# A change to a kernel

A Trainium2 kernel in raw Bass. Each change is traced through the code before it is run; then its result is given, and at the end why.

## The inputs

From the reference program:

~~~python
kernel_name = 'mk_cond_resid_d4_seqx_r2_b9a6c9'
~~~

The reference program's inputs, by name, type and shape:

~~~text
x: float32 [128, 128, 2048]
cond_128: float32 [128, 128]
fside_S_0: float32 [128]
L0_cond_weight: float32 [128, 32, 9]
L0_cond_c_weight: float32 [128, 128]
L1_cond_W0: float32 [128, 128]
L1_cond_b0: float32 [128]
L1_cond_W1: float32 [128, 128]
L1_cond_b1: float32 [128]
L1_cond_W2: float32 [128, 8]
L1_cond_b2: float32 [8]
L1_cond_weight: float32 [8, 128, 128, 1]
L1_cond_bias_k: float32 [8, 128]
L2_cond_W0: float32 [128, 128]
L2_cond_b0: float32 [128]
L2_cond_W1: float32 [128, 128]
L2_cond_b1: float32 [128]
L2_cond_W2: float32 [128, 8]
L2_cond_b2: float32 [8]
L2_cond_weight: float32 [8, 128, 128, 1]
L2_cond_bias_k: float32 [8, 128]
L3_cond_weight: float32 [128, 32, 9]
L3_cond_c_weight: float32 [128, 128]
~~~

## The kernel

This version passes the check below. Lines that stand in the diff are not repeated here, as marked.

~~~python
import concourse.bass as bass
from concourse import mybir
from contextlib import ExitStack
def cond_resid_kernel(nc: bass.Bass, a, out):
    f32, f32r = mybir.dt.float32, mybir.dt.float32r
    ALU, ACT, AX = mybir.AluOpType, mybir.ActivationFunctionType, mybir.AxisListType
    B, C, L = a["x"].shape
    GROUP = a["W0"].shape[0]
    TAPS = a["W0"].shape[1] // C
# ... lines 10 to 53 stand in the diff
        m_pair = sb("m_pair", [C, 2, C], f32r)
        m_saved = nc.dram_tensor("m_saved", [ODD, C, 2, C], f32).ap()
# ... lines 56 to 72 stand in the diff
        total = [sb(f"total{l}", [B, 1]) for l in range(2)]
# ... lines 74 to 94 stand in the diff
        small_loaded = sem("small_operands_loaded")
# ... lines 96 to 108 stand in the diff
        h2_ready = sem("hidden2_in_sbuf")
        score_done = sem("scores_in_psum")
        top_ready = sem("score_maximum_negated")
        exp_ready = sem("exponentials_ready")
        share_ready = sem("one_over_their_sum")
        att_ready = sem("attention_ready")
        diag_ready = sem("attention_on_diagonal")
        att_t_done = sem("attention_transposed_in_psum")
        att_t_ready = sem("attention_transposed_in_sbuf")
        mix_done = sem("mix_half_in_psum")
        mix_copied = sem("mix_half_in_sbuf")
        bias_l_done = sem("layer_bias_in_psum")
# ... lines 121 to 144 stand in the diff
        m_done = sem("middle_matrix_in_psum")
        m_ready = sem("middle_matrix_in_sbuf")
# ... lines 147 to 166 stand in the diff
        def halves(tile, half):
            return tile[:, half * PH // 2:(half + 1) * PH // 2, :]
        block = ctx.enter_context(nc.Block())
# ... lines 170 to 182 stand in the diff
            def spread_m(b, slot):
                sp.wait_ge(m_stored, DMA * (b + 1))
                for q in range(PH):
# ... lines 186 to 303 stand in the diff
                act.dma_start(expert[l][:, :, :], a[f"e{l}"].rearrange("k r c -> r k c")
                              ).then_inc(experts_loaded, DMA)
            act.wait_ge(small_loaded, DMA)
            for l in range(2):
# ... lines 308 to 314 stand in the diff
                                     ).then_inc(h2_ready, 1)
            for l in range(2):
                act.wait_ge(top_ready, l + 1)
                nc.scalar.activation(att[l][:, :], early[2 + l][0:B, 0:K], ACT.Exp, bias=top[l][:, :],
                                     accum_out=total[l][:, :]).then_inc(exp_ready, 1)
            for l in range(2):
                for n in range(2):
                    act.wait_ge(mix_done, 2 * l + n + 1)
                    nc.scalar.copy(mix[l][:, :, :].rearrange("p b k -> p (b k)")[:, n * N:(n + 1) * N],
                                   early[2 + n]).then_inc(mix_copied, 1)
            act.wait_ge(bias_l_done, 2)
# ... lines 326 to 385 stand in the diff
                        if k == 0:
                            wait(dve, m_done, b)
                        else:
                            dve.wait_ge(mix_ready[l], K * b + k)
                        nc.vector.scalar_tensor_tensor(mixed[l][:, :], expert[l][:, k, :],
                                                       mix[l][:, b, k:k + 1],
                                                       ident[:, :] if k == 0 else mixed[l][:, :],
# ... lines 393 to 453 stand in the diff
                for h in range(2):
                    ks = slice(h * K // 2, (h + 1) * K // 2)
                    nc.vector.tensor_tensor(vec_part[:, :, ks], mix[l][:, :, ks],
# ... lines 457 to 463 stand in the diff
                nc.vector.tensor_tensor(to[:, :], to[:, :], bias_l[:, l, :], ALU.add
                                        ).then_inc(vec_summed, 1)
# ... lines 466 to 549 stand in the diff
                for g in range(G):
                    for part, x in ((0, x1_hi), (0, x1_lo), (1, x1_hi)):
                        for q in range(PH):
                            mm = nc.tensor.matmul(tile[:, q, :], m_rows[rows_of(q), slot, g, part, :],
# ... lines 554 to 567 stand in the diff
                nc.tensor.matmul(early[l][:, 0:B], w0[l][:, :], cond_t[:, :], start=True, stop=True
                                 ).then_inc(h1_done, 1)
            for l in range(2):
                nc.tensor.matmul(early[2 + l][:, 0:B], cw[l][:, :], cond_t[:, :], start=True, stop=True
                                 ).then_inc(ctx_done, 1)
            for l in range(2):
                pe.wait_ge(h1_ready, l + 1)
                nc.tensor.matmul(early[l][:, 0:B], w1[l][:, :], h1[l][:, :], start=True, stop=True
                                 ).then_inc(h2_done, 1)
            pe.wait_ge(ident_ready, 1)
            pe.wait_ge(rows_loaded, 2 * DMA)
            pe.wait_ge(ctx_ready, 2)
            for l in range(2):
                pe.wait_ge(h2_ready, l + 1)
# ... lines 582 to 593 stand in the diff
                                    ).then_inc(att_t_done, 1)
            pe.wait_ge(exp_ready, 2)
            for l in range(2):
                pe.wait_ge(diag_ready, l + 1)
# ... lines 598 to 606 stand in the diff
                                 start=True, stop=True).then_inc(bias_l_done, 1)
            def expert_vectors(l):
                w, vector = ((expert_t, bias1), (expert[1], carried))[l]
                for k in range(K):
                    mm = nc.tensor.matmul(vec_ps[:, k // (K // 2), k % (K // 2) * B:][:, 0:B],
                                          w[:, k, :], vector[:, :], start=True, stop=True)
                mm.then_inc(vec_done, 1)
            pe.wait_ge(bias4_all, 1)
            pe.wait_ge(bias_l_ready, 1)
            pe.wait_ge(expert_t_loaded, DMA)
            expert_vectors(0)
            pe.wait_ge(mix_copied, 4)
            middle_matrix(0, banks[1])
            middle(0, 0, banks[0])
# ... lines 621 to 646 stand in the diff
    from concourse.bass_utils import run_bass_kernel_spmd
    def grouped(w):
        out_c, in_c, k = w.shape
        return w.reshape(out_c // in_c, in_c, in_c, k).transpose(2, 3, 0, 1).reshape(in_c, -1)
    v = {n: np.asarray(x) for n, x in inputs.items()}
    laid = {
        "x": v["x"],
        "W0": grouped(v["L0_cond_weight"]), "W1": grouped(v["L3_cond_weight"]),
        "e0": v["L1_cond_weight"][..., 0], "e1": v["L2_cond_weight"][..., 0].transpose(0, 2, 1),
        "e0_t": v["L1_cond_weight"][..., 0].transpose(0, 2, 1),
    }
    middle = [f"L{l + 1}_cond_" for l in range(2)]
    laid["small"] = np.concatenate(
        [v["cond_128"].T, v["fside_S_0"][:, None], *(v[n + "W0"] for n in middle),
         *(v[n + "W1"] for n in middle), v["L0_cond_c_weight"].T, v["L3_cond_c_weight"].T,
         *(v[n + "W2"] for n in middle), *(v[n + "b0"][:, None] for n in middle),
         *(v[n + "b1"][:, None] for n in middle)], axis=1)
    laid["b2"] = np.stack([v[n + "b2"] for n in middle])[None]
    laid["bias_k"] = np.stack([v[n + "bias_k"] for n in middle], axis=1)
    nc = bacc.Bacc("TRN2", target_bir_lowering=False, num_devices=1)
    arrays, args = {}, {}
    for name, x in laid.items():
        x = np.ascontiguousarray(x)
        arrays[f"in_{name}"] = x
        args[name] = nc.dram_tensor(f"in_{name}", x.shape, mybir.dt.from_np(x.dtype),
                                    kind="ExternalInput").ap()
    out = nc.dram_tensor("out", v["x"].shape, mybir.dt.from_np(v["x"].dtype),
                         kind="ExternalOutput").ap()
    cond_resid_kernel(nc, args, out)
    return run_bass_kernel_spmd(nc, [arrays], core_ids=[0]).results[0]["out"]
~~~

## The check

Each version is built for the chip and then run in the instruction-level simulator with its race detector on. The run must end, and the outputs must be finite and agree with the reference within bounds. A version can fail by a data race, a semaphore race, a deadlock, NaN or inf, wrong values, a read of memory that it has not written, or a refusal by the build. The simulator fills memory that was never written with NaN and refuses most reads of bytes that still belong to an earlier tile.

## Change 1, to the kernel above

~~~diff
--- before.py
+++ after.py
@@ -10,44 +10,26 @@
     G = C // GROUP
     PH = C // GROUP
     N = L // PH
-    BLK = (PH + TAPS - 1) // PH
-    HALO = BLK // 2
-    STRIPS = PH * BLK
+    EDGE = TAPS // 2
     K = a["e0"].shape[0]
     DMA = 16
     ODD = 2
-    out_rows = out.rearrange("b (g c) l -> b c g l", g=G)
-    def of_group(g):
-        return slice(g, G * (GROUP - 1) + g + 1, G)
     def rows_of(n):
         return slice(GROUP * n, GROUP * (n + 1))
-    def by_channel(columns):
-        return columns.rearrange("p (g c) -> p c g", g=G)
     ctx = ExitStack()
     with ctx:
         def sb(name, shape, dt=f32):
             return ctx.enter_context(nc.sbuf_tensor(name, shape, dt))
         def sem(name):
             return ctx.enter_context(nc.semaphore(name))
-        x_in = sb("x_in", [C, ODD, L])
-        x_hi = sb("x_hi", [C, PH // 2, N + 2 * HALO, 2], f32r)
-        x_lo = sb("x_lo", [C, PH // 2, N + 2 * HALO, 2], f32r)
+        x_in = sb("x_in", [C, ODD, L + 2 * EDGE])
         x1_hi = sb("x1_hi", [C, G, N], f32r)
         x1_lo = sb("x1_lo", [C, G, N], f32r)
-        x3_ch = sb("x3_ch", [C, PH, N])
-        x3_ph = sb("x3_ph", [C, G, N])
-        x3_hi = sb("x3_hi", [C, G, N + 2 * HALO], f32r)
-        x3_lo = sb("x3_lo", [C, G, N + 2 * HALO], f32r)
-        x4_ph = sb("x4_ph", [C, G, N])
-        x4_ch = sb("x4_ch", [C, PH, N])
-        x_out = sb("x_out", [C, ODD, L])
-        taps0 = sb("taps0", [C, TAPS, GROUP])
-        w0_hi = sb("w0_hi", [C, STRIPS, PH, GROUP], f32r)
-        w0_lo = sb("w0_lo", [C, STRIPS, PH, GROUP], f32r)
-        band = x_out[:, 1, 0:STRIPS * C].rearrange("r (j g o) -> r j g o", j=STRIPS, g=G)
-        w1_hi = sb("w1_hi", [C, BLK, G, C], f32r)
-        w1_lo = sb("w1_lo", [C, BLK, G, C], f32r)
+        x3 = sb("x3", [C, L + 2 * EDGE])
+        x4 = sb("x4", [C, ODD, G, N])
+        taps = [sb(f"taps{l}", [C, TAPS, G, GROUP]) for l in range(2)]
         expert = [sb(f"expert{l}", [C, K, C]) for l in range(2)]
+        expert_t = sb("expert_t", [C, K, C])
         mix = [sb(f"mix{l}", [C, B, K]) for l in range(2)]
         mixed = [sb(f"mixed{l}", [C, C]) for l in range(2)]
         m_t = sb("m_t", [C, C])
@@ -56,17 +38,18 @@
         m_rows = sb("m_rows", [C, ODD, G, 2, C], f32r)
         bias1 = sb("bias1", [C, B])
         bias_l = sb("bias_l", [C, 2, B])
-        bias4 = sb("bias4", [C, B])
         bias4_ch = sb("bias4_ch", [C, B])
+        bias4_g = sb("bias4_g", [C, G, B])
+        bias4 = sb("bias4", [C, G, B])
         bias3 = sb("bias3", [C, B])
-        bias3_ch = sb("bias3_ch", [C, B])
         carried = sb("carried", [C, B])
-        bias3_now = sb("bias3_now", [C, 1])
-        bias4_now = sb("bias4_now", [C, 1])
+        bias3_now = sb("bias3_now", [C, ODD])
+        bias4_now = sb("bias4_now", [C, ODD, G])
         ident = sb("ident", [C, C])
         ones = sb("ones", [C, C])
-        turn = sb("turn", [C, C])
         in_rank = sb("in_rank", [C, GROUP])
+        in_group = sb("in_group", [C, G])
+        spread = sb("spread", [C, PH, GROUP])
         b2 = sb("b2", [1, 2, K])
         bias_k = sb("bias_k", [K, 2, C])
         top = [sb(f"top{l}", [B, 1]) for l in range(2)]
@@ -74,21 +57,16 @@
         share = [sb(f"share{l}", [B, 1]) for l in range(2)]
         att = [sb(f"att{l}", [B, K]) for l in range(2)]
         att_t = sb("att_t", [K, 2, B])
-        att_diag = [t[0:B, :, :].rearrange("p g n -> p (g n)")[:, 0:B * K] for t in (x4_ph, x4_ch)]
-        expert_t = x3_ph[:, :, :].rearrange("p g n -> p (g n)")[:, 0:K * C].rearrange(
-            "p (k c) -> p k c", k=K)
-        vec_part = x3_ch[:, :, :].rearrange("p q n -> p (q n)")[:, 0:B * K].rearrange(
-            "p (b k) -> p b k", k=K)
-        spare = x3_ph[:, G // 2:, :].rearrange("p g n -> p (g n)")
-        small = spare[:, 0:a["small"].shape[1]]
+        att_diag = [sb(f"att_diag{l}", [B, B, K]) for l in range(2)]
+        vec_part = sb("vec_part", [C, B, K])
+        small = sb("small", list(a["small"].shape))
         columns = iter(range(small.shape[1]))
         def take(width):
             first = [next(columns) for _ in range(width)][0]
             return small[:, first:first + width]
         cond_t, side = take(B), take(1)
         w0, w1, cw, w2, b0, b1 = ([take(width) for l in range(2)] for width in (C, C, C, K, 1, 1))
-        spare = x3_ch[:, PH // 2:, :].rearrange("p q n -> p (q n)")
-        h1, h2 = ([spare[:, (2 * n + l) * B:(2 * n + l + 1) * B] for l in range(2)] for n in range(2))
+        h1, h2 = ([sb(f"h{n}_{l}", [C, B]) for l in range(2)] for n in (1, 2))
         banks = [ctx.enter_context(nc.psum_tensor(f"banks{n}", [C, PH, N], f32)) for n in range(2)]
         early = [banks[1][:, n, :] for n in range(PH)]
         vec_ps = banks[1][:, 0:2, 0:K // 2 * B]
@@ -96,13 +74,11 @@
         rows_loaded = sem("b2_and_bias_k_loaded")
         experts_loaded = sem("experts_loaded")
         expert_t_loaded = sem("transposed_experts_loaded")
-        taps0_loaded = sem("conv1_taps_loaded")
-        taps1_placed = sem("conv4_taps_placed")
-        zeroed = sem("ident_ones_halos_filled")
-        strips_zeroed = sem("conv1_weights_zeroed")
+        taps_loaded = [sem(f"taps{l}_loaded") for l in range(2)]
+        zeroed = sem("ident_ones_edges_filled")
         ident_ready = sem("identity_ready")
-        rank_ready = sem("row_in_group_mask_ready")
-        turn_ready = sem("channel_order_matrix_ready")
+        masks_ready = sem("rank_group_and_spread_masks_ready")
+        taps_ready = sem("taps_with_residual")
         h1_done = sem("hidden1_in_psum")
         h1_ready = sem("hidden1_in_sbuf")
         h2_done = sem("hidden2_in_psum")
@@ -121,24 +97,14 @@
         bias_l_ready = sem("layer_bias_in_sbuf")
         ctx_done = sem("context_in_psum")
         ctx_ready = sem("context_bias_in_sbuf")
-        bias4_done = sem("bias4_by_row_in_psum")
-        bias4_all = sem("bias4_by_row_in_sbuf")
+        bias4_g_ready = sem("bias4_by_group_ready")
+        bias4_done = sem("bias4_by_segment_row_in_psum")
+        bias4_all = sem("bias4_by_segment_row_in_sbuf")
         vec_done = sem("expert_vectors_in_psum")
         vec_weighted = sem("expert_vectors_weighted")
         vec_summed = sem("expert_vectors_summed")
-        bias3_done = sem("x3_bias_by_row_in_psum")
-        bias3_all = sem("x3_bias_by_row_in_sbuf")
-        taps0_ready = sem("conv1_taps_with_residual")
-        w0_hi_ready = sem("conv1_weights_high")
-        w0_lo_ready = sem("conv1_weights_low")
-        band_zeroed = sem("band_zeroed")
-        band_ready = sem("band_with_residual")
-        w1_hi_ready = sem("conv4_weights_high")
-        w1_lo_ready = sem("conv4_weights_low")
         x_loaded = [sem(f"x_loaded{n}") for n in range(ODD)]
-        x_hi_ready = sem("x_high_ready")
-        x_lo_ready = sem("x_low_ready")
-        conv1_done = sem("conv1_group_done")
+        conv1_done = sem("conv1_done")
         x1_high = sem("x1_half_high_ready")
         x1_split = sem("x1_half_split")
         mix_ready = [sem(f"mixed_matrix{l}_term_added") for l in range(2)]
@@ -147,20 +113,15 @@
         m_high = sem("middle_matrix_high_ready")
         m_split = sem("middle_matrix_split")
         m_stored = sem("middle_matrix_in_dram")
-        m_spread = sem("middle_matrix_spread_to_phase_rows")
+        m_spread = sem("middle_matrix_spread_to_segment_rows")
         bias3_ready = sem("x3_bias_ready")
-        mid_done = sem("middle_phase_done")
+        mid_done = sem("middle_done")
         x3_ready = sem("x3_half_evacuated")
-        x3_moved = [sem(f"x3_group{g}_moved_to_phase_rows") for g in range(G)]
-        x3_high = sem("x3_group_high_ready")
-        x3_split = sem("x3_group_split")
-        bias4_ready = sem("bias4_ready")
-        conv4_done = sem("conv4_group_done")
+        bias4_ready = sem("x4_bias_ready")
+        conv4_done = sem("conv4_done")
         x4_ready = sem("x4_half_evacuated")
-        x4_moved = sem("x4_moved_to_channel_rows")
-        x_joined = sem("x_out_half_joined")
         x_stored = [sem(f"x_stored{n}") for n in range(ODD)]
-        ALL_ZEROED = 2 + 4 * 2
+        ALL_ZEROED = 2 + 2 * ODD + 2
         def wait(eng, s, value):
             if not (isinstance(value, int) and value <= 0):
                 eng.wait_ge(s, value)
@@ -170,13 +131,8 @@
         @block.sync
         def _(sp):
             def load(b, slot):
-                wait(sp, x_lo_ready, b - 1)
-                sp.dma_start(x_in[:, slot, :], a["x"][b, :, :]).then_inc(x_loaded[slot], DMA)
-            def move_x3(b):
-                sp.wait_ge(x3_ready, 2 * b + 2)
-                for g in range(G):
-                    sp.dma_start(x3_ph[:, g, :], x3_ch[of_group(g), :, :]
-                                 ).then_inc(x3_moved[g], DMA)
+                wait(sp, conv1_done, b - 1)
+                sp.dma_start(x_in[:, slot, EDGE:L + EDGE], a["x"][b, :, :]).then_inc(x_loaded[slot], DMA)
             def save_m(b, slot):
                 sp.wait_ge(m_split, b + 1)
                 sp.dma_start(m_saved[slot, :, :, :], m_pair[:, :, :].bitcast(f32)).then_inc(m_stored, DMA)
@@ -186,118 +142,82 @@
                     sp.dma_start(m_rows[rows_of(q), slot, :, :, :].bitcast(f32),
                                  m_saved[slot, :, :, :].rearrange("(g c) t o -> c g t o", g=G)
                                  ).then_inc(m_spread, DMA)
-            def move_x4(b, half):
-                sp.wait_ge(x4_ready, 2 * b + half + 1)
-                for g in range(half * G // 2, (half + 1) * G // 2):
-                    sp.dma_start(x4_ch[of_group(g), :, :], x4_ph[:, g, :]
-                                 ).then_inc(x4_moved, DMA)
             def store(b, slot):
-                sp.wait_ge(x_joined, 2 * b + 2)
-                sp.dma_start(out_rows[b, :, :, :], x_out[:, slot, :]).then_inc(x_stored[slot], DMA)
-            def step(b, slot, first=False, load_next=True, last=False):
-                if not (first and slot == 0):
-                    move_x3(b - 1)
-                if load_next:
-                    load(b + 2, slot)
-                if not first:
+                sp.wait_ge(x4_ready, 2 * b + 2)
+                rows = out[b, :, :].rearrange("(g o) (p n) -> p o g n", g=G, p=PH)
+                for p in range(PH):
+                    sp.dma_start(rows[p], x4[rows_of(p), slot, :, :]).then_inc(x_stored[slot], DMA)
+            def step(b, slot, early=B, load_next=True, last=False):
+                if early >= 2:
                     store(b - 2, slot)
                 if not last:
                     save_m(b + 1, 1 - slot)
-                if not (first and slot == 0):
-                    move_x4(b - 1, 0)
+                if load_next:
+                    load(b + 2, slot)
                 if not last:
                     spread_m(b + 1, 1 - slot)
-                if not (first and slot == 0):
-                    move_x4(b - 1, 1)
             load(0, 0)
-            taps = a["W0"].rearrange("c (k g o) -> c k g o", k=TAPS, g=G)
-            for g in range(G):
-                sp.dma_start(taps0[rows_of(g), :, :], taps[:, :, g, :]).then_inc(taps0_loaded, DMA)
-            sp.dma_start(expert_t, a["e0_t"].rearrange("k r c -> r k c")).then_inc(expert_t_loaded, DMA)
-            load(1, 1)
-            sp.wait_ge(band_zeroed, 1)
-            taps = a["W1"].rearrange("c (k g o) -> c k g o", k=TAPS, g=G)
-            for p in range(PH):
-                rows, first = slice(p, PH * (GROUP - 1) + p + 1, PH), PH - 1 - p
-                sp.dma_start(band[rows, first:first + TAPS, :, :], taps).then_inc(taps1_placed, DMA)
+            for l in range(2):
+                for g in range(G):
+                    sp.dma_start(taps[l][rows_of(g), :, :, :],
+                                 a[f"W{l}"].rearrange("c (k g o) -> c k g o", k=TAPS, g=G)
+                                 ).then_inc(taps_loaded[l], DMA)
+                if l == 0:
+                    sp.dma_start(expert_t[:, :, :], a["e0_t"].rearrange("k r c -> r k c")
+                                 ).then_inc(expert_t_loaded, DMA)
+                    load(1, 1)
             save_m(0, 0)
             spread_m(0, 0)
             for b in range(ODD):
-                step(b, b, first=True)
+                step(b, b, early=b)
             with sp.Fori(1, B // ODD - 1) as i:
                 for odd in range(ODD):
                     step(ODD * i + odd, odd)
             for b in range(B - ODD, B):
                 step(b, b % ODD, load_next=False, last=(b == B - 1))
-            move_x3(B - 1)
-            store(B - 2, 0)
-            for half in range(2):
-                move_x4(B - 1, half)
-            store(B - 1, 1)
+            for b in range(B - ODD, B):
+                store(b, b % ODD)
             for slot in range(ODD):
-                sp.wait_ge(x_stored[slot], DMA * B // ODD)
+                sp.wait_ge(x_stored[slot], DMA * PH * B // ODD)
         @block.gpsimd
         def _(pool):
             pool.memset(ident[:, :], 0.0).then_inc(zeroed, 1)
             pool.memset(ones[:, :], 1.0).then_inc(zeroed, 1)
-            for h in (x_hi, x_lo):
-                for edge in (h[:, :, 0:HALO, :], h[:, :, N + HALO:N + 2 * HALO, :]):
-                    pool.memset(edge.bitcast(f32), 0.0).then_inc(zeroed, 1)
-            for h in (x3_hi, x3_lo):
-                for edge in (h[:, :, 0:HALO], h[:, :, N + HALO:N + 2 * HALO]):
-                    pool.memset(edge.bitcast(f32), 0.0).then_inc(zeroed, 1)
+            for row in (x_in[:, 0, :], x_in[:, 1, :], x3[:, :]):
+                for edge in (row[:, 0:EDGE], row[:, L + EDGE:L + 2 * EDGE]):
+                    pool.memset(edge, 0.0).then_inc(zeroed, 1)
             pool.wait_ge(zeroed, ALL_ZEROED)
             pool.affine_select(out=ident[:, :], in_=ident[:, :], compare_op=ALU.not_equal, fill=1.0,
                                base=0, pattern=[[-1, C]], channel_multiplier=1
                                ).then_inc(ident_ready, 1)
-            for w in (w0_hi, w0_lo):
-                pool.memset(w[:, :, :, :].bitcast(f32), 0.0).then_inc(strips_zeroed, 1)
-            pool.memset(band[:, :, :, :], 0.0).then_inc(band_zeroed, 1)
         @block.scalar
         def _(act):
-            def high_x(b, slot, turn):
-                act.wait_ge(x_loaded[slot], DMA * (turn + 1))
-                wait(act, conv1_done, G * b)
-                nc.scalar.copy(x_hi[:, :, HALO:N + HALO, :],
-                               x_in[:, slot, :].rearrange("c (n h i) -> c h n i", h=PH // 2, i=2)
-                               ).then_inc(x_hi_ready, 1)
-            def high_x1(b, tile, half):
-                if half == 0:
-                    wait(act, mid_done, PH * b)
-                act.wait_ge(conv1_done, G * b + (half + 1) * G // 2)
-                nc.scalar.copy(halves(x1_hi, half), halves(tile, half)).then_inc(x1_high, 1)
-            def join(b, slot, turn, half):
-                if half == 0:
-                    act.wait_ge(x4_moved, DMA * G * (b + 1))
-                    wait(act, x_stored[slot], DMA * turn)
-                    act.wait_ge(bias4_ready, b + 1)
-                nc.scalar.activation(halves(x_out[:, slot, :].rearrange("c (n p) -> c p n", p=PH), half),
-                                     halves(x4_ch, half), ACT.Identity, bias=bias4_now[:, :]
-                                     ).then_inc(x_joined, 1)
-            def evacuate_x4(b, tile, half):
-                if half == 0:
-                    wait(act, x4_moved, DMA * G * b)
-                act.wait_ge(conv4_done, G * b + (half + 1) * G // 2)
-                nc.scalar.copy(halves(x4_ph, half), halves(tile, half)).then_inc(x4_ready, 1)
-            def evacuate_x3(b, tile):
+            def high_x1(b, tile):
+                act.wait_ge(conv1_done, b + 1)
+                for half in range(2):
+                    nc.scalar.copy(halves(x1_hi, half), halves(tile, half)).then_inc(x1_high, 1)
+            def evacuate_x4(b, slot, turn, tile):
+                wait(act, x_stored[slot], DMA * PH * turn)
+                act.wait_ge(bias4_ready, b + 1)
+                act.wait_ge(conv4_done, b + 1)
+                for g in range(G // 2):
+                    done = nc.scalar.activation(x4[:, slot, g, :], tile[:, g, :], ACT.Identity,
+                                                bias=bias4_now[:, slot, g:g + 1])
+                done.then_inc(x4_ready, 1)
+            def evacuate_x3(b, slot, tile):
                 act.wait_ge(bias3_ready, b + 1)
-                act.wait_ge(mid_done, PH * (b + 1))
+                act.wait_ge(mid_done, b + 1)
                 for half in range(2):
-                    nc.scalar.activation(halves(x3_ch, half), halves(tile, half), ACT.Identity,
-                                         bias=bias3_now[:, :]).then_inc(x3_ready, 1)
-            def step(b, slot, turn, first=False, last=False):
-                if not first:
-                    for half in range(2):
-                        join(b - 2, slot, turn - 1, half)
-                for half in range(2):
-                    high_x1(b, banks[slot], half)
-                if not last:
-                    high_x(b + 1, 1 - slot, turn + slot)
-                if not (first and slot == 0):
-                    for half in range(2):
-                        evacuate_x4(b - 1, banks[1 - slot], half)
-                evacuate_x3(b, banks[slot])
-            act.dma_start(small, a["small"]).then_inc(small_loaded, DMA)
+                    columns = x3[:, EDGE:L + EDGE].rearrange("c (p n) -> c p n", p=PH)
+                    nc.scalar.activation(halves(columns, half), halves(tile, half), ACT.Identity,
+                                         bias=bias3_now[:, slot:slot + 1]).then_inc(x3_ready, 1)
+            def step(b, slot, turn, early=B):
+                if early >= 1:
+                    evacuate_x3(b - 1, 1 - slot, banks[1 - slot])
+                high_x1(b, banks[slot])
+                if early >= 1:
+                    evacuate_x4(b - 1, 1 - slot, turn - 1 + slot, banks[1 - slot])
+            act.dma_start(small[:, :], a["small"]).then_inc(small_loaded, DMA)
             act.dma_start(b2[:, :, :], a["b2"]).then_inc(rows_loaded, DMA)
             act.dma_start(bias_k[:, :, :], a["bias_k"]).then_inc(rows_loaded, DMA)
             for l in range(2):
@@ -308,7 +228,6 @@
                 act.wait_ge(h1_done, l + 1)
                 nc.scalar.activation(h1[l][:, :], early[l][:, 0:B], ACT.Gelu, bias=b0[l][:, :]
                                      ).then_inc(h1_ready, 1)
-            high_x(0, 0, 0)
             for l in range(2):
                 act.wait_ge(h2_done, l + 1)
                 nc.scalar.activation(h2[l][:, :], early[l][:, 0:B], ACT.Gelu, bias=b1[l][:, :]
@@ -326,60 +245,71 @@
             nc.scalar.copy(bias_l[:, :, :].rearrange("p l b -> p (l b)"), early[1][:, 2 * B:4 * B]
                            ).then_inc(bias_l_ready, 1)
             act.wait_ge(bias4_done, 1)
-            nc.scalar.copy(bias4_ch[:, :], early[0][:, 0:B]).then_inc(bias4_all, 1)
+            nc.scalar.copy(bias4[:, :, :].rearrange("p g b -> p (g b)"), early[0]).then_inc(bias4_all, 1)
             for b in range(2 * ODD):
-                step(b, b % ODD, b // ODD, first=(b < ODD))
-            with act.Fori(2, B // ODD - 1) as i:
+                step(b, b % ODD, b // ODD, early=b)
+            with act.Fori(2, B // ODD) as i:
                 for odd in range(ODD):
                     step(ODD * i + odd, odd, i)
-            for b in range(B - ODD, B):
-                step(b, b % ODD, b // ODD, last=(b == B - 1))
-            for half in range(2):
-                join(B - 2, 0, B // ODD - 1, half)
-            for half in range(2):
-                evacuate_x4(B - 1, banks[0], half)
-            for half in range(2):
-                join(B - 1, 1, B // ODD - 1, half)
+            evacuate_x3(B - 1, 1, banks[1])
+            evacuate_x4(B - 1, 1, B // ODD - 1, banks[1])
         @block.vector
         def _(dve):
             dve.wait_ge(ident_ready, 1)
             nc.vector.tensor_reduce(in_rank[:, :], ident[:, :].rearrange("p (g c) -> p c g", g=G),
-                                    AX.X, ALU.add).then_inc(rank_ready, 1)
-            nc.vector.tensor_copy(turn[:, :].rearrange("p (c g) -> p c g", g=G), by_channel(ident[:, :])
-                                  ).then_inc(turn_ready, 1)
+                                    AX.X, ALU.add).then_inc(masks_ready, 1)
+            nc.vector.tensor_reduce(in_group[:, :], ident[:, :].rearrange("p (g c) -> p g c", g=G),
+                                    AX.X, ALU.add).then_inc(masks_ready, 1)
+            dve.wait_ge(masks_ready, 2)
+            nc.vector.tensor_copy(spread[:, :, :], in_rank[:, :].unsqueeze(1).broadcast_to([C, PH, GROUP])
+                                  ).then_inc(masks_ready, 1)
+            def add_residual(l):
+                dve.wait_ge(taps_loaded[l], DMA * G)
+                centre = taps[l][:, EDGE, :, :]
+                nc.vector.tensor_tensor(centre, centre,
+                                        in_rank[:, :].unsqueeze(1).broadcast_to([C, G, GROUP]), ALU.add
+                                        ).then_inc(taps_ready, 1)
+            add_residual(0)
             dve.wait_ge(small_loaded, DMA)
-            for l, to in enumerate((bias1, bias4)):
+            for l, to in enumerate((bias1, bias4_ch)):
                 dve.wait_ge(ctx_done, l + 1)
                 nc.vector.tensor_scalar(to[:, :], early[2 + l][:, 0:B], side[:, :], None, ALU.add
                                         ).then_inc(ctx_ready, 1)
-            dve.wait_ge(taps0_loaded, DMA * G)
-            dve.wait_ge(rank_ready, 1)
-            nc.vector.tensor_tensor(taps0[:, TAPS // 2, :], taps0[:, TAPS // 2, :], in_rank[:, :], ALU.add
-                                    ).then_inc(taps0_ready, 1)
-            dve.wait_ge(taps0_ready, 1)
-            dve.wait_ge(strips_zeroed, 2)
-            for p in range(PH):
-                nc.vector.tensor_copy(w0_hi[:, p:p + TAPS, p, :], taps0[:, :, :]).then_inc(w0_hi_ready, 1)
+            dve.wait_ge(ctx_ready, 2)
+            nc.vector.tensor_tensor(bias4_g[:, :, :], bias4_ch[:, :].unsqueeze(1).broadcast_to([C, G, B]),
+                                    in_group[:, :].unsqueeze(2).broadcast_to([C, G, B]), ALU.mult
+                                    ).then_inc(bias4_g_ready, 1)
             for l in range(2):
                 dve.wait_ge(score_done, l + 1)
                 nc.vector.tensor_reduce(top[l][:, :], early[2 + l][0:B, 0:K], AX.X, ALU.max, negate=True
                                         ).then_inc(top_ready, 1)
-            for p in range(PH):
-                dve.wait_ge(w0_hi_ready, p + 1)
-                nc.vector.tensor_tensor(w0_lo[:, p:p + TAPS, p, :], taps0[:, :, :],
-                                        w0_hi[:, p:p + TAPS, p, :].bitcast(f32), ALU.subtract
-                                        ).then_inc(w0_lo_ready, 1)
-            def low_x(b, slot):
-                dve.wait_ge(x_hi_ready, b + 1)
-                nc.vector.tensor_tensor(x_lo[:, :, HALO:N + HALO, :],
-                                        x_in[:, slot, :].rearrange("c (n h i) -> c h n i", h=PH // 2, i=2),
-                                        x_hi[:, :, HALO:N + HALO, :].bitcast(f32), ALU.subtract
-                                        ).then_inc(x_lo_ready, 1)
-            def low_x1(b, tile, half):
-                dve.wait_ge(x1_high, 2 * b + half + 1)
-                nc.vector.tensor_tensor(halves(x1_lo, half), halves(tile, half),
-                                        halves(x1_hi, half).bitcast(f32), ALU.subtract
-                                        ).then_inc(x1_split, 1)
+            for l in range(2):
+                dve.wait_ge(exp_ready, l + 1)
+                nc.vector.reciprocal(share[l][:, :], total[l][:, :]).then_inc(share_ready, 1)
+                dve.wait_ge(share_ready, l + 1)
+                nc.vector.tensor_scalar(att[l][:, :], att[l][:, :], share[l][:, :], None, ALU.mult
+                                        ).then_inc(att_ready, 1)
+                dve.wait_ge(att_ready, l + 1)
+                nc.vector.tensor_tensor(att_diag[l][:, :, :],
+                                        att[l][:, :].unsqueeze(1).broadcast_to([B, B, K]),
+                                        ident[0:B, 0:B].unsqueeze(2).broadcast_to([B, B, K]), ALU.mult
+                                        ).then_inc(diag_ready, 1)
+            dve.wait_ge(att_t_done, 2)
+            nc.vector.tensor_copy(att_t[:, :, :].rearrange("k l b -> k (l b)"), early[1][0:K, 0:2 * B]
+                                  ).then_inc(att_t_ready, 1)
+            def low_x1(b, tile):
+                for half in range(2):
+                    dve.wait_ge(x1_high, 2 * b + half + 1)
+                    nc.vector.tensor_tensor(halves(x1_lo, half), halves(tile, half),
+                                            halves(x1_hi, half).bitcast(f32), ALU.subtract
+                                            ).then_inc(x1_split, 1)
+            def evacuate_x4(b, slot, turn, tile):
+                wait(dve, x_stored[slot], DMA * PH * turn)
+                dve.wait_ge(bias4_ready, b + 1)
+                dve.wait_ge(conv4_done, b + 1)
+                nc.vector.tensor_tensor(halves(x4[:, slot, :, :], 1), halves(tile, 1),
+                                        bias4_now[:, slot, G // 2:].unsqueeze(2).broadcast_to(
+                                            [C, G // 2, N]), ALU.add).then_inc(x4_ready, 1)
             def mix_experts(b):
                 for k in range(K):
                     for l in range(2):
@@ -393,61 +323,29 @@
                                                        ALU.mult, ALU.add).then_inc(mix_ready[l], 1)
             def split_m(b, tile):
                 dve.wait_ge(m_done, b + 1)
-                nc.vector.tensor_copy(m_t[:, :].rearrange("p (c g) -> p c g", g=G),
-                                      by_channel(tile[:, PH - 1, 0:C])).then_inc(m_ready, 1)
+                nc.vector.tensor_copy(m_t[:, :], tile[:, PH - 1, 0:C]).then_inc(m_ready, 1)
                 wait(dve, m_stored, DMA * b)
                 dve.wait_ge(m_ready, b + 1)
                 nc.vector.tensor_copy(m_pair[:, 0, :], m_t[:, :]).then_inc(m_high, 1)
                 dve.wait_ge(m_high, b + 1)
                 nc.vector.tensor_tensor(m_pair[:, 1, :], m_t[:, :], m_pair[:, 0, :].bitcast(f32),
                                         ALU.subtract).then_inc(m_split, 1)
-            def split_x3(b):
-                for g in range(G + 1):
-                    if g < G:
-                        dve.wait_ge(x3_moved[g], DMA * (b + 1))
-                        nc.vector.tensor_copy(x3_hi[:, g, HALO:N + HALO], x3_ph[:, g, :]
-                                              ).then_inc(x3_high, 1)
-                    if g >= 1:
-                        dve.wait_ge(x3_high, G * b + g)
-                        nc.vector.tensor_tensor(x3_lo[:, g - 1, HALO:N + HALO], x3_ph[:, g - 1, :],
-                                                x3_hi[:, g - 1, HALO:N + HALO].bitcast(f32),
-                                                ALU.subtract).then_inc(x3_split, 1)
-            def set_bias3(b):
-                wait(dve, x3_ready, 2 * b)
-                nc.vector.tensor_scalar(bias3_now[:, :], bias3_ch[:, bass.ds(b, 1)], 0.0, None, ALU.add
-                                        ).then_inc(bias3_ready, 1)
-            def set_bias4(b):
-                wait(dve, x_joined, 2 * b)
-                nc.vector.tensor_scalar(bias4_now[:, :], bias4_ch[:, bass.ds(b, 1)], 0.0, None, ALU.add
-                                        ).then_inc(bias4_ready, 1)
-            def step(b, slot, first=False, load_next=True, last=False):
-                if not (first and slot == 0):
-                    split_x3(b - 1)
-                set_bias3(b)
-                if not first:
-                    set_bias4(b - 2)
-                for half in range(2):
-                    low_x1(b, banks[slot], half)
+            def set_biases(b, slot):
+                wait(dve, x3_ready, 2 * (b - 1))
+                nc.vector.tensor_scalar(bias3_now[:, slot:slot + 1], bias3[:, bass.ds(b, 1)], 0.0, None,
+                                        ALU.add).then_inc(bias3_ready, 1)
+                wait(dve, x4_ready, 2 * (b - 1))
+                nc.vector.tensor_scalar(bias4_now[:, slot, :], bias4[:, :, b], 0.0, None,
+                                        ALU.add).then_inc(bias4_ready, 1)
+            def step(b, slot, turn, early=B, mix_next=True, last=False):
+                set_biases(b, slot)
                 if not last:
                     split_m(b + 1, banks[1 - slot])
-                    low_x(b + 1, 1 - slot)
-                if load_next:
+                if mix_next:
                     mix_experts(b + 2)
-            low_x(0, 0)
-            for l in range(2):
-                dve.wait_ge(exp_ready, l + 1)
-                nc.vector.reciprocal(share[l][:, :], total[l][:, :]).then_inc(share_ready, 1)
-                dve.wait_ge(share_ready, l + 1)
-                nc.vector.tensor_scalar(att[l][:, :], att[l][:, :], share[l][:, :], None, ALU.mult
-                                        ).then_inc(att_ready, 1)
-                dve.wait_ge(att_ready, l + 1)
-                nc.vector.tensor_tensor(att_diag[l].rearrange("p (b k) -> p b k", k=K),
-                                        att[l][:, :].unsqueeze(1).broadcast_to([B, B, K]),
-                                        ident[0:B, 0:B].unsqueeze(2).broadcast_to([B, B, K]), ALU.mult
-                                        ).then_inc(diag_ready, 1)
-            dve.wait_ge(att_t_done, 2)
-            nc.vector.tensor_copy(att_t[:, :, :].rearrange("k l b -> k (l b)"), early[1][0:K, 0:2 * B]
-                                  ).then_inc(att_t_ready, 1)
+                low_x1(b, banks[slot])
+                if early >= 1:
+                    evacuate_x4(b - 1, 1 - slot, turn - 1 + slot, banks[1 - slot])
             def carry_bias(l):
                 of, to = ((bias1, carried), (carried, bias3))[l]
                 dve.wait_ge(vec_done, l + 1)
@@ -457,7 +355,7 @@
                                             vec_ps[:, h, :].rearrange("p (k b) -> p b k", b=B),
                                             ALU.mult).then_inc(vec_weighted, 1)
                 dve.wait_ge(vec_weighted, 2 * l + 2)
-                nc.vector.tensor_reduce(to[:, :], vec_part, AX.X, ALU.add).then_inc(vec_summed, 1)
+                nc.vector.tensor_reduce(to[:, :], vec_part[:, :, :], AX.X, ALU.add).then_inc(vec_summed, 1)
                 dve.wait_ge(vec_summed, 3 * l + 1)
                 nc.vector.tensor_tensor(to[:, :], to[:, :], of[:, :], ALU.add).then_inc(vec_summed, 1)
                 dve.wait_ge(vec_summed, 3 * l + 2)
@@ -466,84 +364,41 @@
             dve.wait_ge(experts_loaded, 2 * DMA)
             dve.wait_ge(mix_copied, 4)
             mix_experts(0)
-            for half in range(2):
-                low_x1(0, banks[0], half)
+            low_x1(0, banks[0])
             split_m(0, banks[1])
             dve.wait_ge(bias_l_ready, 1)
             carry_bias(0)
             mix_experts(1)
             carry_bias(1)
-            dve.wait_ge(bias3_done, 1)
-            nc.vector.tensor_copy(bias3_ch[:, :], early[2][:, 0:B]).then_inc(bias3_all, 1)
-            dve.wait_ge(bias3_all, 1)
-            set_bias3(0)
+            dve.wait_ge(vec_summed, 6)
+            dve.wait_ge(bias4_all, 1)
+            set_biases(0, 0)
             split_m(1, banks[1])
-            low_x(1, 1)
             mix_experts(2)
-            dve.wait_ge(taps1_placed, DMA * PH)
-            for q in range(PH):
-                column = band[:, PH * HALO + PH - 1 - q, :, :]
-                same = ident[:, :].rearrange("r (o q) -> r q o", q=PH)[:, q, :]
-                nc.vector.tensor_tensor(column, column, same.unsqueeze(1).broadcast_to([C, G, GROUP]),
-                                        ALU.add).then_inc(band_ready, 1)
-            def columns_of(q):
-                return (band[:, PH - 1 - q:PH * (BLK - 1) + PH - q:PH, :, :],
-                        *(w[:, :, :, :].rearrange("r m g (o q) -> r q m g o", q=PH)[:, q]
-                          for w in (w1_hi, w1_lo)))
-            dve.wait_ge(band_ready, PH)
-            for q in range(PH):
-                whole, high, _ = columns_of(q)
-                nc.vector.tensor_copy(high, whole).then_inc(w1_hi_ready, 1)
-            for q in range(PH):
-                whole, high, low = columns_of(q)
-                dve.wait_ge(w1_hi_ready, q + 1)
-                nc.vector.tensor_tensor(low, whole, high.bitcast(f32), ALU.subtract
-                                        ).then_inc(w1_lo_ready, 1)
-            dve.wait_ge(bias4_all, 1)
+            add_residual(1)
             for b in range(1, 2 * ODD):
-                step(b, b % ODD, first=(b < ODD))
+                step(b, b % ODD, b // ODD, early=b)
             with dve.Fori(2, B // ODD - 1) as i:
                 for odd in range(ODD):
-                    step(ODD * i + odd, odd)
+                    step(ODD * i + odd, odd, i)
             for b in range(B - ODD, B):
-                step(b, b % ODD, load_next=False, last=(b == B - 1))
-            split_x3(B - 1)
-            set_bias4(B - 2)
-            set_bias4(B - 1)
+                step(b, b % ODD, b // ODD, mix_next=False, last=(b == B - 1))
+            evacuate_x4(B - 1, 1, B // ODD - 1, banks[1])
         @block.tensor
         def _(pe):
-            def conv1_strips(b, tile, strips):
-                for d in strips:
-                    shift, q = d // PH, d % PH
-                    for w, x in ((w0_hi, x_hi), (w0_hi, x_lo), (w0_lo, x_hi)):
+            def conv_taps(l, row, tile, which):
+                for t in which:
+                    for p in range(PH):
                         for g in range(G):
-                            mm = nc.tensor.matmul(
-                                tile[:, g, :], w[rows_of(g), d, :, :].rearrange("c q o -> c (q o)"),
-                                x[rows_of(g), q // 2, shift:shift + N, q % 2],
-                                start=(d == 0 and x is x_hi and w is w0_hi),
-                                stop=(d == STRIPS - 1 and w is w0_lo))
-                            if d == STRIPS - 1 and w is w0_lo:
-                                mm.then_inc(conv1_done, 1)
-            def conv1(b, tile):
-                pe.wait_ge(x_lo_ready, b + 1)
-                wait(pe, x4_ready, 2 * (b - 1))
-                conv1_strips(b, tile, range(STRIPS))
+                            mm = nc.tensor.matmul(tile[rows_of(p), g, :], taps[l][rows_of(g), t, g, :],
+                                                  row[rows_of(g), N * p + t:N * p + t + N],
+                                                  start=(t == 0), stop=(t == TAPS - 1))
+                return mm
             def middle_matrix(b, tile):
                 pe.wait_ge(mix_ready[0], K * (b + 1))
                 pe.wait_ge(mix_ready[1], K * (b + 1))
                 nc.tensor.matmul(tile[:, PH - 1, 0:C], mixed[0][:, :], mixed[1][:, :], start=True,
                                  stop=True).then_inc(m_done, 1)
-            def conv4(b, tile, m_aside):
-                for g in range(G):
-                    pe.wait_ge(x3_split, G * b + g + 1)
-                    if g == G - 1 and m_aside:
-                        pe.wait_ge(m_ready, b + 3)
-                    for m in range(BLK):
-                        for w, x in ((w1_hi, x3_hi), (w1_hi, x3_lo), (w1_lo, x3_hi)):
-                            mm = nc.tensor.matmul(tile[:, g, :], w[:, m, g, :], x[:, g, m:m + N],
-                                                  start=(m == 0 and x is x3_hi and w is w1_hi),
-                                                  stop=(m == BLK - 1 and w is w1_lo))
-                    mm.then_inc(conv4_done, 1)
             def middle(b, slot, tile):
                 pe.wait_ge(m_spread, DMA * G * (b + 1))
                 pe.wait_ge(x1_split, 2 * b + 2)
@@ -554,14 +409,25 @@
                                                   x[rows_of(q), g, :],
                                                   start=(g == 0 and part == 0 and x is x1_hi),
                                                   stop=(g == G - 1 and part == 1))
-                            if g == G - 1 and part == 1:
-                                mm.then_inc(mid_done, 1)
-            def step(b, slot, last=False):
-                conv1(b, banks[slot])
+                mm.then_inc(mid_done, 1)
+            FIRST = range(0, 4)
+            REST = range(4, TAPS)
+            def step(b, slot, turn, last=False):
+                loaded, evacuated = DMA * (turn + 1), 2 * (b - 1)
+                if not isinstance(b, int):
+                    loaded, evacuated = pe.to_reg(loaded), pe.to_reg(evacuated)
+                pe.wait_ge(taps_ready, 1)
+                pe.wait_ge(x_loaded[slot], loaded)
+                wait(pe, x4_ready, evacuated)
+                conv_taps(0, x_in[:, slot, :], banks[slot], FIRST)
+                pe.wait_ge(x3_ready, 2 * b)
                 if not last:
-                    pe.wait_ge(x3_ready, 2 * b)
                     middle_matrix(b + 1, banks[1 - slot])
-                conv4(b - 1, banks[1 - slot], not last)
+                conv_taps(0, x_in[:, slot, :], banks[slot], REST).then_inc(conv1_done, 1)
+                pe.wait_ge(taps_ready, 2)
+                if not last:
+                    pe.wait_ge(m_ready, b + 2)
+                conv_taps(1, x3, banks[1 - slot], range(TAPS)).then_inc(conv4_done, 1)
                 middle(b, slot, banks[slot])
             pe.wait_ge(small_loaded, DMA)
             for l in range(2):
@@ -582,12 +448,14 @@
                 nc.tensor.matmul(early[2 + l][0:B, 0:K], h2[l][:, :], w2[l][:, :], start=True, stop=False)
                 nc.tensor.matmul(early[2 + l][0:B, 0:K], ones[0:1, 0:B], b2[:, l, :], start=False,
                                  stop=True).then_inc(score_done, 1)
-            pe.wait_ge(turn_ready, 1)
-            nc.tensor.matmul(early[0][:, 0:B], turn[:, :], bias4[:, :], start=True, stop=True
+            pe.wait_ge(bias4_g_ready, 1)
+            pe.wait_ge(masks_ready, 3)
+            nc.tensor.matmul(early[0], spread[:, :, :].rearrange("c p o -> c (p o)"),
+                             bias4_g[:, :, :].rearrange("c g b -> c (g b)"), start=True, stop=True
                              ).then_inc(bias4_done, 1)
-            pe.wait_ge(w0_lo_ready, PH)
-            pe.wait_ge(x_lo_ready, 1)
-            conv1_strips(0, banks[0], range(0, STRIPS // 2))
+            pe.wait_ge(taps_ready, 1)
+            pe.wait_ge(x_loaded[0], DMA)
+            conv_taps(0, x_in[:, 0, :], banks[0], FIRST)
             pe.wait_ge(att_ready, 2)
             for l in range(2):
                 nc.tensor.transpose(early[1][0:K, l * B:(l + 1) * B], att[l][:, :], ident[0:B, 0:B]
@@ -598,9 +466,10 @@
                 for n in range(2):
                     if l == 1:
                         pe.wait_ge(mix_copied, n + 1)
-                    nc.tensor.matmul(early[2 + n], ones[0:B, :], att_diag[l][:, n * N:(n + 1) * N],
+                    nc.tensor.matmul(early[2 + n], ones[0:B, :],
+                                     att_diag[l][:, :, :].rearrange("p b k -> p (b k)")[:, n * N:(n + 1) * N],
                                      start=True, stop=True).then_inc(mix_done, 1)
-            conv1_strips(0, banks[0], range(STRIPS // 2, STRIPS))
+            conv_taps(0, x_in[:, 0, :], banks[0], REST).then_inc(conv1_done, 1)
             pe.wait_ge(att_t_ready, 1)
             for l in range(2):
                 nc.tensor.matmul(early[1][:, (2 + l) * B:(3 + l) * B], bias_k[:, l, :], att_t[:, l, :],
@@ -621,26 +490,21 @@
             pe.wait_ge(vec_summed, 3)
             pe.wait_ge(experts_loaded, 2 * DMA)
             expert_vectors(1)
-            pe.wait_ge(vec_summed, 6)
-            nc.tensor.matmul(early[2][:, 0:B], turn[:, :], bias3[:, :], start=True, stop=True
-                             ).then_inc(bias3_done, 1)
             pe.wait_ge(m_ready, 1)
             middle_matrix(1, banks[1])
-            pe.wait_ge(x_lo_ready, 2)
-            pe.wait_ge(bias3_all, 1)
+            pe.wait_ge(vec_summed, 6)
             pe.wait_ge(m_ready, 2)
-            conv1_strips(1, banks[1], range(STRIPS))
-            pe.wait_ge(x3_ready, 2)
-            middle_matrix(2, banks[0])
-            pe.wait_ge(w1_lo_ready, PH)
-            conv4(0, banks[0], True)
-            middle(1, 1, banks[1])
+            for b in range(1, ODD):
+                step(b, b % ODD, b // ODD)
             with pe.Fori(1, B // ODD - 1) as i:
                 for odd in range(ODD):
-                    step(ODD * i + odd, odd)
+                    step(ODD * i + odd, odd, i)
             for b in range(B - ODD, B):
-                step(b, b % ODD, last=(b == B - 1))
-            conv4(B - 1, banks[0], False)
+                step(b, b % ODD, b // ODD, last=(b == B - 1))
+            pe.wait_ge(taps_ready, 2)
+            pe.wait_ge(x3_ready, 2 * B)
+            pe.wait_ge(x4_ready, 2 * (B - 1))
+            conv_taps(1, x3, banks[1], range(TAPS)).then_inc(conv4_done, 1)
 def kernel(**inputs):
     import numpy as np
     import concourse.bacc as bacc
~~~

### Trace

1. Hunks in order.
   - Shapes and tiles: BLK, HALO, STRIPS and the hi/lo conv tiles go. `x_in` gets edges. `x3`, `x4`, `taps`, `expert_t`, `att_diag`, `vec_part`, `small`, `h1` and `h2` become own tiles. `in_group`, `spread` and `bias4_g` are new, and the bias tiles get slots.
   - Semaphores: the x3/x4 move and weight-split ones go. `masks_ready`, `taps_ready`, `taps_loaded` and `bias4_g_ready` are new. `ALL_ZEROED` is now 8.
   - SP: no on-chip moves; a store is four DMAs.
   - Pool: edge memsets.
   - ACT: `evacuate_x3`, `high_x1`, half of x4.
   - DVE: masks, residual in the taps, biases, the other half of x4.
   - PE: `conv_taps` in plain fp32, one increment per conv, waits rearranged.

2. Shapes. The bias4 copy needs G*B = N; the mix halves need B*K = 2N. With C=128, GROUP=32: G=PH=4, N=512, B=128, K=8, L=2048, and the old strip layout gives TAPS=9, EDGE=4. One `banks[n][:, q, :]` is 2 KiB, one PSUM bank. The large SBUF tiles (x_in 16448, x1 16384, x3 8224, x4 16384, taps 9216, experts 12288, mix 8192, m_rows 8192, att_diag 8192, vec_part 4096, small about 3.7 KB) stay near 111 KB per partition, far below the limit.

3. Is `conv_taps` legal and correct? Stationary `taps[l][rows_of(g), t, g, :]` is 32x32, moving `row[rows_of(g), N*p+t : +N]` starts at the same partition, output is `tile[rows_of(p), g, :]`. Largest column: 1536+8+512 = 2056 = L+8. Bank g is written only by row tile g, so the Trainium skill's (PSUM page) collision between row tiles is avoided. `start=(t == 0)` clears one bank × quadrant p, and each (p,g) pair has its own. Legal.

4. Layout. conv1 gives row (p,o), group g. `middle` contracts `m_rows[rows_of(q), slot, g]`, row c = channel 32g+c, with `x1[rows_of(q), g]`, and writes all 128 channels of segment q to bank q. `m_t` keeps natural order, as the spread `"(g c) t o -> c g t o"` expects. x3 column EDGE+512p+n is channel-major, as conv4 needs. The store `"(g o) (p n) -> p o g n"` matches x4. The residual adds `in_rank` at t=4 in every g block; on rows_of(g), block g gets o==c. Correct.

5. Bias4. out[(p,o),(g,b)] = sum over c of in_rank[c,o]·in_group[c,g]·bias4_ch[c,b], which is channel 32g+o. `masks_ready` reaches 2 before the spread copy and 3 before PE reads `spread`; `ctx_ready` 2 precedes `bias4_g`. The result fills `early[0]`; `expert_vectors(0)` overwrites that bank only after `bias4_all`. Before it, h2 of early[0] was read under `h2_ready`. Closed.

6. Who fills the edges before PE reads them? The memsets are 2+6 = 8 = 2+2*2+2, then `ident_ready`, which PE waits for before any conv. x3 edges are covered by the same wait. The loads and evacuations touch only EDGE..L+EDGE.

7. PE step b against banks. FIRST(b) writes banks[slot], last holding conv4(b-2); `x4_ready >= 2(b-1)` covers it. `middle_matrix(b+1)` writes banks[1-slot] bank 3, holding middle(b-1); `x3_ready >= 2b` precedes it. conv4(b-1) then waits `m_ready >= b+2`. `middle(b)` overwrites x1 after `x1_split >= 2b+2`. b=1: x4 wait 0 skipped, x3_ready 2, m_ready 3. b=2: 2, 4, 4. b=127: 252, 254, no matrix. After the loop conv4(127) goes to banks[1] after x3_ready 256.

8. b=1 also inherits the prologue's banks[1]: `vec_ps` is read by DVE until vec_summed 6, and the middle matrix 1 until m_ready 2; both are waited. For b=0, FIRST and REST live in banks[0] while the prologue uses banks[1].

9. Could x3 be overwritten while conv4 reads it? `evacuate_x3(b-1)` waits mid_done b; middle(b-1) is issued after conv4(b-2), and the Trainium skill (TensorE page) states that MATMULs start and end in program order. The same order makes the single conv increment sound. x1_hi is protected since ACT has already passed mid_done b. x1_lo follows through x1_high.

10. Can mixed increments meet x4_ready? ACT and DVE each add 1 per batch. ACT's increment for b-1 needs conv4_done b, which PE issues only after x4_ready 2(b-1), so both increments of b-2 are in. ACT's increment rides on its second activation; the skill calls ScalarE's queue strict FIFO but does not state completion order outright. That remains a small risk. ACT reads banks 0-1, DVE banks 2-3, so no bank conflict. high_x1 and low_x1 both read each half, DVE only after its wait on `x1_high` for that half.

11. Slots. `evacuate_x4(b-1, 1-slot, turn-1+slot)`: b=1 gives turn 0; b=2 batch 1 turn 0; b=3 batch 2 turn 1, x_stored[0] 64 from store(0) in SP step 2; last batch 127 uses 64*63. The closing wait is 4096 = 64 stores of four DMAs. `bias4_now[slot]` is rewritten after x4_ready 2(b-1), `bias3_now` after x3_ready 2(b-1).

12. x_in: load(b+2) waits conv1_done b+1, which also proves middle(b-1) done before `spread_m(b+1)` reuses the m_rows slot. For b=126 there is no load, but m_split 128 follows middle_matrix(127), behind middle(125). Is m_spread mixed? spread(b+1) may start before spread(b) has been waited for: its gates include m_split, conv1_done and m_stored, all before the wait in middle(b). The earlier order had gates m_split, x4_ready and m_stored, also before that wait, so the overlap is not created here; it stays a small doubt.

13. Deadlock? Step b: DVE biases need batch b-2; ACT evacuates x3(b-1); PE makes matrix b+1 from mixes of DVE step b-1; DVE splits it; PE runs REST, conv4; ACT x1, DVE x1_lo and x4; SP saves after store(b-2). Every wait points back. Prologue: split_m(0) lets middle(0) go, then carry_bias, vec_summed 6, split_m(1), mix(2), `taps_ready` 2 before conv4(0). ACT's loop runs b=4..127, then two evacuations. Totals match.

14. Dynamic `bias4[:, :, b]` resembles `mix[l][:, b, k:k+1]`; `pe.to_reg` values go straight into waits. The names `early` and `columns` are shadowed only in functions that do not need the outer ones.

15. Nothing found fails. The riskiest new access is ACT's rewrite of the single x3 tile, closed by `act.wait_ge(mid_done, b + 1)`. The forecast is a pass, with residual doubt on the m_spread sharing and the half-signalled ACT pair.

Verdict before the run: it passes the check (chance of passing: 80 in 100).

### Result

The version passed the check. It also gave the right result on a Trainium2 chip.

## Why change 1 passed

A near version failed with a semaphore race:

~~~text
SemaphoreRace: Activation (I-350) increments semaphore 152:x4_half_evacuated from 255 to 256 and is not ordered after SP (I-205)'s wait for it >= 254, which can be met by DVE (I-985) (incremented it to 253) and also by this update: on hardware the wait may pass after either.
~~~

From that version to this one:

~~~diff
--- before.py
+++ after.py
@@ -504,4 +504,5 @@
             pe.wait_ge(taps_ready, 2)
             pe.wait_ge(x3_ready, 2 * B)
+            pe.wait_ge(x4_ready, 2 * (B - 1))
             conv_taps(1, x3, banks[1], range(TAPS)).then_inc(conv4_done, 1)
 def kernel(**inputs):
~~~

The fragile place is `x4_ready`, which counts for two engines: per batch ACT adds one after its half and DVE adds one after its half. SP's `sp.wait_ge(x4_ready, 2 * b + 2)` tells nothing about who counted. It is sound only if each engine's count of batch b is ordered after both counts of b-1, or after SP's wait for them.

Inside `step`, PE's `wait(pe, x4_ready, evacuated)`, with `evacuated` equal to `2 * (b - 1)`, precedes conv4(b-1), and both evacuations wait for `conv4_done`. The last conv4 stands outside `step`, so it has its own line, `pe.wait_ge(x4_ready, 2 * (B - 1))`, which is 254.

The near version lacked only that line. `x3_ready` at 256 does not cover x4. ACT could then finish its half of batch 127 while DVE's half of 126 was still out. The message shows this: SP's wait for 254, the one for `store(B - 2)`, can be met by DVE's update or by ACT's last one, so the store could read an unwritten half of `x4`. With the line, conv4(127) follows both increments of 126. The rule comes from the message and the counts from the code. Harm by the near version on a chip: not run.

The trace in hindsight. The forecast was right. Step 10 decided it: it asks whether mixed increments can meet `x4_ready` and closes this with PE's wait for 2(b-1). At the tail, b = 128, that value is 254. Step 7 gives the tail only as "after x3_ready 256", leaving out the x4 wait beside it, so the deciding line was never quoted, and step 15 ranked the x3 rewrite as riskiest. Step 2 infers the sizes; the message's 254 and 256 agree with B = 128. Step 14's dynamic index rested on likeness, and the build accepted it. The check reported no race for the ACT pair of step 10 or the shared `m_spread` of step 12; the chip run gave the right result once but does not prove either order on the chip.

To carry over. When two engines increment one semaphore and a third waits on the sum, check that each batch's counts are ordered after both counts of the previous batch, or after the wait for them, and check again at the last batch where it is issued outside the loop's step function.
